# A change to a kernel

A Trainium2 kernel in raw Bass. Each change is traced through the code before it is run; then its result is given, and at the end why.

## The inputs

From the reference program:

~~~python
kernel_name = 'mk_audio_tower_d1_tok_audfeat768_r4_790319'
~~~

The reference program's inputs, by name, type and shape:

~~~text
x: float32 [64, 125, 192]
L0_tok_W_w: float32 [192, 192]
L0_tok_W_b: float32 [192]
L0_tok_b: float32 [192]
L0_tok_V_w: float32 [1, 192]
L0_tok_V_b: float32 [1]
L0_tok_P_w: float32 [192, 192]
L0_tok_P_b: float32 [192]
L0_attn_w_q: float32 [8, 192, 96]
L0_attn_w_k: float32 [8, 192, 96]
L0_attn_w_v: float32 [8, 192, 96]
L0_attn_w_o: float32 [8, 96, 192]
L0_attn_rel_emb: float32 [8, 199, 96, 1]
L0_ffn_gate_weight: float32 [8, 192]
L0_ffn_gate_bias: float32 [8]
L0_ffn_w1: float32 [8, 128, 192]
L0_ffn_w2: float32 [8, 192, 128]
L0_ffn_w3: float32 [8, 128, 192]
L0_ffn_sw1: float32 [128, 192]
L0_ffn_sw2: float32 [192, 128]
L0_ffn_sw3: float32 [128, 192]
~~~

## The kernel

This version passes the check below. Parts that the changes do not touch are left out, as marked.

~~~python
import concourse.bass as bass
from concourse import mybir
from contextlib import ExitStack
FP32 = mybir.dt.float32
F32R = mybir.dt.float32r
ALU = mybir.AluOpType
ACT = mybir.ActivationFunctionType
AX = mybir.AxisListType.X
B, S, D = 64, 125, 192
NP = (S - 4) // 2 + 1
H, DH = 8, 96
E, INTER = 8, 128
GB = 4
NG = B // GB
PAIRS = GB // 2
TT = 2 * NP
GT = GB * NP
DA, DB = 128, D - 128
LO = 64
KS = LO + NP
HP = H // 2
# ... lines 22 to 26 left out
    def at(self, g, k):
        return self.sem, g * self.n + k
# ... lines 29 to 34 left out
def audio_tower_kernel(nc, x, xT, tok_wT, tok_bias, tok_v, tok_vb, tok_pT, tok_pb, wqT, wkT, wvT, wo, rel, gate_w,
# ... lines 36 to 39 left out
    with ctx:
        def sb(name, shape, dt=FP32, where=ctx):
            return where.enter_context(nc.sbuf_tensor(name, shape, dt))
# ... lines 43 to 73 left out
        score_raw, score = sb("score_raw", [S, GB]), sb("score", [S, GB])
        neg_max, max_diag = sb("neg_max", [GB, NP]), sb("max_diag", [GB, GB, NP])
        band = sb("band", [S, GB, NP])
# ... lines 77 to 90 left out
        h2, h2_res = sb("h2", [TT, PAIRS, D]), sb("h2_res", [TT, PAIRS, D])
        st2, mv2, ve2, rs2 = (sb("st2", [TT, PAIRS, 6]), sb("mv2", [TT, PAIRS, 2]), sb("ve2", [TT, PAIRS]),
                              sb("rs2", [TT, PAIRS]))
        xn2 = sb("xn2", [TT, PAIRS, D])
        x2_a = [sb(f"x2_a{n}", [DA, GT], F32R) for n in range(2)]
        x2_b2, x2_blo = sb("x2_b2", [2 * DB, GT], F32R), sb("x2_blo", [DB, GT], F32R)
# ... lines 97 to 104 left out
        cwT = sb("cwT", [40, GT], F32R)
# ... lines 106 to 121 left out
        bank = {n: ctx.enter_context(nc.psum_tensor(f"bank_{n}", [128, 512], FP32))
                for n in ("logit", "probT", "ca", "cb", "up", "gate_up", "s0", "s1")}
# ... lines 124 to 128 left out
        a_mm, a_tanh = signal("a_mm", 2), signal("a_tanh", 2)
        av, sc_raw, sc, scT = signal("av", 1), signal("sc_raw", 1), signal("sc", 1), signal("scT", 1)
        nm, nmd, band_mm, band_in, band_e = (signal(n, 1) for n in ("nm", "nmd", "band_mm", "band_in", "band_e"))
        mix_mm, mix_sb, rden, p_mm2, h1_ok = (signal("mix_mm", 1), signal("mix_sb", 2), signal("rden", 1),
                                              signal("proj_mm", 1), signal("h1_ok", 2))
# ... lines 134 to 137 left out
        x1_mm, x1_hi, x1_lo = signal("x1_mm", 1), signal("x1_hi", 3), signal("x1_lo", 2)
# ... lines 139 to 144 left out
        o_mm, h2_ok, st2_ok, mv2_ok, ve2_ok, rs2_ok, xn2_ok, h2_kept = (
            signal("o_mm", 2), signal("h2_ok", 2), signal("st2_ok", 2), signal("mv2_ok", 2), signal("ve2_ok", 1),
            signal("rs2_ok", 1), signal("xn2_ok", 2), signal("h2_kept", 1))
        x2_mm, x2_hi, x2_lo = signal("x2_mm", 1), signal("x2_hi", 3), signal("x2_lo", 2)
        g_mm, g_th = signal("g_mm", 1), signal("g_th", 1)
        GATE_STEPS = 21
        g_step = signal("g_step", GATE_STEPS)
        cwt_mm, cwt_hi, cwt_lo = signal("cwt_mm", 1), signal("cwt_hi", 1), signal("cwt_lo", 1)
        cw_mm, w_ok = signal("cw_mm", HP), signal("w_ok", HP)
        up_mm, tanh_ok, u_ok, v_ok, hid_hi, hid_lo = (
            signal(n, HP + 1) for n in ("up_mm", "tanh_ok", "u_ok", "v_ok", "hid_hi", "hid_lo"))
        y_mm, out_ok, out_sent = signal("y_mm", 2), signal("out_ok", 2), signal("out_sent", 16)
        def unit(u):
            return (1, slice(E, E + 1)) if u == 0 else (2, slice(2 * u - 2, 2 * u))
        class Section:
            def __init__(self, i, key):
                self.i, self.key = i, key
                self.t, self.a, self.f, self.y = key < NG - 1, 0 <= key < NG, 1 <= key <= NG, key >= 2
                self.tg, self.ag, self.fg, self.yg = i + 1, i, i - 1, i - 2
            def has(self, stage):
                return {"t": self.t, "a": self.a, "f": self.f, "y": self.y}[stage]
            def group(self, stage):
                return {"t": self.tg, "a": self.ag, "f": self.fg, "y": self.yg}[stage]
        LOOP = 3
        def sections(eng, body):
            for i in range(-1, LOOP):
                body(Section(i, i))
            with eng.Fori(LOOP, NG - 2) as i:
                body(Section(i, LOOP))
            for i in range(NG - 2, NG + 2):
                body(Section(i, i))
        UNITS = HP + 1
        USES = {}
        for j in range(GB):
            USES["logit", j] = ("logit", "a", sub_ok, j + 1)
# ... lines 180 to 185 stand in the diff
            USES["gate_up", u] = ("gate_up", "f", v_ok, u + 1)
        USES["o", 1] = ("probT", "a", h2_ok, 2)
# ... lines 188 to 200 stand in the diff
            here = [(sec, u) for u in order[:order.index(name)]]
            before = [(Section(sec.i - 1, sec.key - 1), u) for u in order] if sec.key >= 0 else []
            for where, u in reversed(before + here):
                _, stage, sig, k = USES[u]
                if where.has(stage):
                    pe.wait_ge(*sig.at(where.group(stage), k))
                    return
        def at(name):
            return bank[USES[name][0]]
        UP_CHUNKS = 3
        SMALL_LOADS, LATE_LOADS = 5, 7
        PRODUCTS = [(k, hp, c0, cn) for k in range(2) for hp in range(HP) for c0, cn in ((0, DA), (DA, DB))]
        PREP_BANKS = ["logit", "probT", "ca", "cb", "up", "gate_up"]
        block = ctx.enter_context(nc.Block())
        @block.sync
        def _(sp):
            def load_x(g):
                sp.dma_start(xin_a[:, :], xT[0:DA, bass.ds(g * (GB * S), GB * S)]).then_inc(x_loaded.sem, 16)
                sp.dma_start(xin_b[0:DB, :], xT[DA:D, bass.ds(g * (GB * S), GB * S)]).then_inc(x_loaded.sem, 16)
                sp.dma_start(xin[:, :, :], x[bass.ds(g * GB, GB), :, :].rearrange("b s d -> s b d"))\
                    .then_inc(x_loaded.sem, 16)
            sp.dma_start(ident[:, :], c_ident).then_inc(d_ident, 16)
            load_x(0)
            for dst, src in ((v_row[:, :], tok_v.partition_broadcast(S)), (vb_col[:, :], tok_vb.partition_broadcast(S)),
                             (band_raw[:, :], c_band), (diag_mask[:, :, :], c_diag),
                             (pb_row[:, :], tok_pb.partition_broadcast(TT))):
                sp.dma_start(dst, src).then_inc(d_small, 16)
            sp.dma_start(tp_a[:, :], tok_pT[0:DA, :]).then_inc(d_proj, 16)
            sp.dma_start(tp_b[:, :], tok_pT[DA:D, :]).then_inc(d_proj, 16)
            sp.dma_start(r_up_a[:, 0:E, 0, :], w1T[0:DA]).then_inc(d_up, 16)
            sp.dma_start(r_up_a[:, 0:E, 1, :], w3T[0:DA]).then_inc(d_up, 16)
            sp.dma_start(r_up_a[:, E, 0, :], sw1T[0:DA]).then_inc(d_up, 16)
# ... lines 233 to 241 left out
            def body(s):
                if s.y:
                    sp.wait_ge(*out_ok.at(s.yg, 2))
# ... lines 245 to 249 left out
                if s.t:
                    sp.wait_ge(*xn_hi_ok.at(s.tg, 1))
                    sp.wait_ge(*xn_lo_ok.at(s.tg, 1))
                    if s.a:
                        sp.wait_ge(*cb_mm.at(s.ag, GB))
# ... lines 255 to 264 left out
        def _(pe):
# ... lines 266 to 268 left out
            nc.tensor.transpose(bank["s0"][0:H, 0:2 * NP - 1], rel_sum[:, :], ident[0:2 * NP - 1, 0:2 * NP - 1])\
# ... lines 270 to 282 left out
            def hidden(ex, n, kind, dst):
                for e in range(n):
                    o = dst[:, e * GT:(e + 1) * GT]
                    wa, wl, wb = (w[:, ex + e, kind, :] for w in (up_a[0], up_a[1], up_b))
                    mm(o, wa, x2_a[0][:, :], start=True, stop=False)
                    mm(o, wa, x2_a[1][:, :], start=False, stop=False)
                    mm(o, wl, x2_a[0][:, :], start=False, stop=False)
                    mm(o, wb, x2_b2[:, :], start=False, stop=False)
                    last = mm(o, wb[0:DB], x2_blo[:, :], start=False, stop=True)
                return last
            def out_proj(s, t):
                free(pe, s, ("o", t))
                g = s.ag
# ... lines 296 to 309 left out
            def logits(s, j):
                free(pe, s, ("logit", j))
                if j == 0:
                    pe.wait_ge(*z_lo.at(s.ag, 8))
# ... lines 314 to 325 left out
            def prob_transpose(s, j):
                free(pe, s, ("probT", j))
                pe.wait_ge(*pn_ok.at(s.ag, j + 1))
# ... lines 329 to 333 left out
            def context(s, j):
                if j == 0:
                    pe.wait_ge(*xc_moved.at(s.ag, 96))
                pe.wait_ge(*pt_lo.at(s.ag, j + 1))
                for name, sig, c0, cn in (("ca", ca_mm, 0, DA), ("cb", cb_mm, DA, DB)):
# ... lines 339 to 342 left out
            def token_scores(s, m):
                free(pe, s, ("score", m))
# ... lines 345 to 350 left out
                for e in range(2):
                    o = at(("score", m))[0:S, e * D:(e + 1) * D]
# ... lines 353 to 356 left out
            def experts(s, u, kind):
                if u == 0:
                    if kind == 0:
                        pe.wait_ge(*x2_lo.at(s.fg, 2))
                        free(pe, s, ("up", 0))
                    last = hidden(E, 1, kind, at(("up", 0))[:, kind * GT:(kind + 1) * GT])
                else:
                    name = (("up", u), ("gate_up", u))[kind]
                    free(pe, s, name)
                    last = hidden(2 * u - 2, 2, kind, at(name))
                if kind:
                    last.then_inc(up_mm.sem, 1)
            def spread_weights(s, j):
                free(pe, s, ("cw", j))
                b = at(("cw", j))
                if j == 0:
                    pe.wait_ge(*cwt_lo.at(s.fg, 1))
                for e in range(2):
                    last = mm(b[:, e * GT:(e + 1) * GT], pick[:, 2 * j + e, :], cwT[:, :], start=True, stop=True)
# ... lines 376 to 390 left out
            def x_transpose(s, name, src, sig, g, ready):
                free(pe, s, (name, 0))
                pe.wait_ge(*ready.at(g, 2))
                o = at((name, 0))
                for t in range(PAIRS):
                    nc.tensor.transpose(o[0:DA, t * TT:(t + 1) * TT], src[:, t, 0:DA], ident[0:TT, 0:TT])
                for t in range(PAIRS):
                    last = nc.tensor.transpose(o[0:DB, GT + t * TT:GT + (t + 1) * TT], src[:, t, DA:D],
                                               ident[0:TT, 0:TT])
                last.then_inc(sig.sem, 1)
            def z_tiles(s, n):
                if n == 0:
                    pe.wait_ge(*x1_lo.at(s.tg, 2))
# ... lines 404 to 418 left out
            def weights_transpose(s):
                free(pe, s, ("cwT", 0))
                pe.wait_ge(*g_step.at(s.fg, GATE_STEPS))
                for t in range(PAIRS):
                    last = nc.tensor.transpose(at(("cwT", 0))[0:E, t * TT:(t + 1) * TT], g_cw[:, t, :], ident[0:TT, 0:TT])
                last.then_inc(cwt_mm.sem, 1)
            def score_transpose(s):
                free(pe, s, ("scT", 0))
                pe.wait_ge(*sc.at(s.tg, 1))
                nc.tensor.transpose(at(("scT", 0))[0:GB, 0:S], score[:, :], ident[0:S, 0:S]).then_inc(scT.sem, 1)
            def spread_maxima(s):
                if s.key < 0:
                    pe.wait_ge(p_const, 1)
                free(pe, s, ("band", 0))
                pe.wait_ge(*nmd.at(s.tg, 1))
                o = at(("band", 0))[0:S, 0:GT]
# ... lines 435 to 437 left out
            def mix_windows(s):
                free(pe, s, ("mix", 0))
                pe.wait_ge(*band_e.at(s.tg, 1))
                for c0, cn, o0 in ((0, DA, 0), (DA, DB, GT)):
                    for b in range(GB):
                        mm(at(("mix", 0))[0:cn, o0 + b * NP:o0 + (b + 1) * NP], xin[:, b, c0:c0 + cn], band[:, b, :],
                           start=True, stop=True)
                for t in range(PAIRS):
                    last = mm(at(("mix", 0))[0:TT, 2 * GT + t:2 * GT + t + 1],
                              band[:, 2 * t:2 * t + 2, :].rearrange("p b q -> p (b q)"), ones[0:S, 0:1],
                              start=True, stop=True)
                last.then_inc(mix_mm.sem, 1)
            def token_proj(s):
                free(pe, s, ("proj", 0))
                pe.wait_ge(*mix_sb.at(s.tg, 2))
                if s.key < 0:
                    pe.wait_ge(d_proj, 32)
                for t in range(PAIRS):
                    o, q = at(("proj", 0))[0:TT, t * D:(t + 1) * D], slice(t * TT, (t + 1) * TT)
                    mm(o, mix_a[:, q], tp_a[:, :], start=True, stop=False)
                    last = mm(o, mix_b[:, q], tp_b[:, :], start=False, stop=True)
                last.then_inc(p_mm2.sem, 1)
            def gate_logits(s):
                free(pe, s, ("gate", 0))
                pe.wait_ge(*x2_lo.at(s.fg, 2))
                if s.key == 1:
                    pe.wait_ge(p_lo, 27)
                for t in range(PAIRS):
                    q = slice(t * TT, (t + 1) * TT)
                    last = split_product(nc.tensor, at(("gate", 0))[0:TT, t * E:(t + 1) * E], x2_a[0][:, q],
                                         x2_a[1][:, q], x2_b2[:, q], x2_blo[:, q], gw_a[0][:, :], gw_a[1][:, :],
                                         gw_b[:, :])
                last.then_inc(g_mm.sem, 1)
# ... lines 471 to 484 stand in the diff
                    prob_transpose(s, 0)
                    logits(s, 1)
                if s.f:
                    gate_logits(s)
                if s.a:
                    context(s, 0)
                if s.f:
                    experts(s, 0, 0)
                    experts(s, 0, 1)
                    experts(s, 1, 0)
                if s.t:
                    score_transpose(s)
                if s.key < 0:
                    products(6, 8)
                if s.a:
                    prob_transpose(s, 1)
                    logits(s, 2)
                if s.f:
                    experts(s, 1, 1)
                if s.a:
                    context(s, 1)
                if s.y:
                    down_proj(s, 1)
                if s.t:
                    spread_maxima(s)
                if s.key < 0:
                    products(8, 12)
                if s.a:
                    prob_transpose(s, 2)
                    out_proj(s, 0)
                    logits(s, 3)
                if s.t:
                    mix_windows(s)
                if s.key < 0:
                    products(12, 16)
                if s.f:
                    weights_transpose(s)
                if s.a:
                    context(s, 2)
                if s.t:
                    token_proj(s)
                if s.f:
                    experts(s, 2, 0)
                    experts(s, 2, 1)
                if s.a:
# ... lines 530 to 543 stand in the diff
                    spread_weights(s, 2)
                if s.t:
# ... lines 546 to 552 stand in the diff
                    for n in range(2, 6):
                        z_tiles(s, n)
            sections(pe, body)
        @block.scalar
        def _(ac):
            def copy(out_, in_, scale=1.0):
                return nc.scalar.activation(out_, in_, ACT.Copy, scale=scale)
            ac.dma_start(rel_raw, rel).then_inc(d_rel, 16)
            ac.dma_start(tw_a[:, :], tok_wT[0:DA, :]).then_inc(d_tok, 16)
            ac.dma_start(tw_b[0:DB, :], tok_wT[DA:D, :]).then_inc(d_tok, 16)
            ac.dma_start(tw_b[DB:DB + 2, :], tok_bias).then_inc(d_tok, 16)
            ac.dma_start(rk[:, :, :], wkT).then_inc(d_qk, 16)
            ac.dma_start(rq[:, :, :], wqT).then_inc(d_qk, 16)
            ac.dma_start(rv[:, :, :], wvT).then_inc(d_vo, 16)
            ac.dma_start(ro[:, :, :], wo).then_inc(d_vo, 16)
            ac.dma_start(r_down[:, 0:E, :], w2T).then_inc(d_down, 16)
            ac.dma_start(r_down[:, E, :], sw2T).then_inc(d_down, 16)
            ac.wait_ge(p_relT, 1)
            copy(rel_sumT[:, 0:2 * NP - 1], bank["s0"][0:H, 0:2 * NP - 1]).then_inc(p_relc, 1)
            def product_highs(first, end):
                for n in range(first, end):
                    k, hp, c0, cn = PRODUCTS[n]
                    src = bank[PREP_BANKS[n % 6]][0:cn, 0:2 * D].rearrange("p (h e) -> p h e", h=2)
                    ac.wait_ge(p_mm, n + 1)
                    hs = slice(2 * hp, 2 * hp + 2)
                    if k == 0:
                        dst = (qk_a[0][:, hp] if c0 == 0 else qk_b[0:DB, hp])
                        copy(dst[:, 0:2, :], src[:, :, 0:DA], DH ** -0.5)
                        copy(dst[:, 2, :].rearrange("p (h e) -> p h e", h=2), src[:, :, DA:D], DH ** -0.5)\
                            .then_inc(p_hi, 1)
                    elif c0 == 0:
                        copy(vo_a[0][:, hs, :], src).then_inc(p_hi, 1)
# ... lines 585 to 604 left out
            def prob_hi(s, j):
                ac.wait_ge(*pt_mm.at(s.ag, j + 1))
                if j:
                    ac.wait_ge(*cb_mm.at(s.ag, j))
                elif s.key > 0:
                    ac.wait_ge(*cb_mm.at(s.ag - 1, GB))
# ... lines 611 to 613 left out
            def context_hi(s, j):
                pb = j % 2
                if s.key == 0 and j == 0:
                    ac.wait_ge(p_lo, 23)
                if pb == 0:
                    if j == 2:
                        ac.wait_ge(*o_mm.at(s.ag, j // 2))
                    elif s.key > 0:
                        ac.wait_ge(*o_mm.at(s.ag - 1, 2))
                ac.wait_ge(*ca_mm.at(s.ag, j + 1))
                copy(c_a[0][:, :, pb, :], bank["ca"][:, 0:H * NP].rearrange("p (h q) -> p h q", h=H))\
                    .then_inc(ca_hi.sem, 1)
                ac.wait_ge(*cb_mm.at(s.ag, j + 1))
                src = bank["cb"][0:DB, 0:H * NP].rearrange("p (h two q) -> p h two q", h=HP, two=2)
                for par in range(2):
                    copy(c_b[0][par * DB:(par + 1) * DB, :, pb, :], src[:, :, par, :]).then_inc(cb_hi.sem, 1)
            def hidden_hi(s, j):
                if j:
                    ac.wait_ge(*w_ok.at(s.fg, j))
                else:
                    ac.wait_ge(*v_ok.at(s.fg, 1))
# ... lines 635 to 638 left out
            def gate_tanh(s, j):
                n = unit(j)[0]
                ac.wait_ge(*up_mm.at(s.fg, j + 1))
                if j >= 2:
                    ac.wait_ge(*hid_lo.at(s.fg, j - 1))
                elif s.key > 1:
                    ac.wait_ge(*hid_lo.at(s.fg - 1, UNITS - j))
                nc.scalar.activation(act[j % 2][:, 0:n, :], at(("up", j))[:, 0:n * GT].rearrange("p (e t) -> p e t", e=n),
                                     ACT.Tanh, scale=0.5).then_inc(tanh_ok.sem, 1)
            def score_tanh(s, m):
# ... lines 649 to 651 left out
                elif m == 0:
                    ac.wait_ge(*sc_raw.at(s.tg - 1, 1))
                nc.scalar.activation(tanh_sb[:, 2 * m:2 * m + 2, :],
                                     at(("score", m))[0:S, 0:2 * D].rearrange("p (e d) -> p e d", e=2),
                                     ACT.Tanh)\
                    .then_inc(a_tanh.sem, 1)
            def x_hi(b, sig_mm, sig, g, xa, xb2):
                ac.wait_ge(*sig_mm.at(g, 1))
                copy(xa[0][:, :], b[:, 0:GT]).then_inc(sig.sem, 1)
                copy(xb2[0:DB, :], b[0:DB, GT:2 * GT]).then_inc(sig.sem, 1)
                copy(xb2[DB:2 * DB, :], b[0:DB, GT:2 * GT]).then_inc(sig.sem, 1)
            def z_high(s, n):
                half, kind = n // 3, n % 3
                ac.wait_ge(*z_mm.at(s.tg, n + 1))
                src = at(("z", n))
                if kind < 2:
                    h0 = 4 * half + 2 * kind
                    copy(z_a[0][:, :, h0:h0 + 2, :].rearrange("p b h k -> p h b k"),
                         src[:, 0:2 * GT].rearrange("p (h b k) -> p h b k", h=2, b=GB)).then_inc(z_hi.sem, 1)
                else:
                    for par in range(2):
                        copy(z_b[0:DB, :, 4 * half + par:4 * half + 4:2, :].rearrange("p b h k -> p h b k"),
                             src[par * DB:(par + 1) * DB, 0:2 * GT].rearrange("p (h b k) -> p h b k", h=2, b=GB))\
                            .then_inc(z_hi.sem, 1)
            def prob_exp(s, j):
                ac.wait_ge(*sub_ok.at(s.ag, j + 1))
                nc.scalar.activation(prob[j % 2][:, :, :], prob[j % 2][:, :, :], ACT.Exp).then_inc(exp_ok.sem, 1)
            def norm_halves(s):
                ac.wait_ge(*xn1_ok.at(s.tg, 2))
                if s.key >= 0:
                    ac.wait_ge(*xc_moved.at(s.tg - 1, 96))
                copy(xn_half[0][:, :, :], xn1[:, :, :]).then_inc(xn_hi_ok.sem, 1)
# ... lines 684 to 689 stand in the diff
                    score_tanh(s, 1)
                if s.key < 0:
                    product_highs(0, 6)
                if s.a:
                    if s.f:
# ... lines 695 to 702 stand in the diff
                    context_hi(s, 0)
                if s.f:
                    ac.wait_ge(*g_mm.at(s.fg, 1))
                    if s.key > 1:
                        ac.wait_ge(*g_step.at(s.fg - 1, 1))
                    nc.scalar.activation(g_tanh[:, :], at(("gate", 0))[0:TT, 0:PAIRS * E], ACT.Tanh, scale=0.5)\
                        .then_inc(g_th.sem, 1)
                    gate_tanh(s, 0)
                if s.a:
                    prob_hi(s, 1)
                    prob_exp(s, 2)
                if s.f:
                    gate_tanh(s, 1)
                if s.a:
                    context_hi(s, 1)
                if s.f:
                    if s.y:
                        ac.wait_ge(*y_mm.at(s.yg, 2))
                    hidden_hi(s, 0)
                    if s.y:
                        ac.wait_ge(*out_ok.at(s.yg, 2))
                    else:
                        ac.wait_ge(*h2_ok.at(s.fg, 2))
                    copy(h2_res[:, :, :], h2[:, :, :]).then_inc(h2_kept.sem, 1)
                if s.a:
                    prob_hi(s, 2)
                if s.key < 0:
                    product_highs(6, 8)
                if s.t:
                    ac.wait_ge(*band_in.at(s.tg, 1))
                    nc.scalar.activation(band[:, :, :], band[:, :, :], ACT.Exp).then_inc(band_e.sem, 1)
                if s.key < 0:
                    product_highs(8, 12)
                if s.t:
                    ac.wait_ge(*mix_mm.at(s.tg, 1))
                    if s.key >= 0:
                        ac.wait_ge(*p_mm2.at(s.tg - 1, 1))
                    copy(mix_a[:, :], at(("mix", 0))[:, 0:GT]).then_inc(mix_sb.sem, 1)
                    copy(mix_b[:, :], at(("mix", 0))[0:DB, GT:2 * GT]).then_inc(mix_sb.sem, 1)
                if s.a:
                    prob_exp(s, 3)
                    context_hi(s, 2)
                if s.f:
                    ac.wait_ge(*cwt_mm.at(s.fg, 1))
                    if s.key > 1:
                        ac.wait_ge(*cw_mm.at(s.fg - 1, HP))
                    else:
                        ac.wait_ge(p_fill, 6)
                    copy(cwT[0:E, :], at(("cwT", 0))[0:E, 0:GT]).then_inc(cwt_hi.sem, 1)
                if s.key < 0:
                    product_highs(12, 16)
                    bias_high()
                    up_highs(0, UP_CHUNKS)
                if s.a:
# ... lines 757 to 766 stand in the diff
                    x_hi(at(("x1", 0)), x1_mm, x1_hi, s.tg, x1_a, x1_b2)
                    if s.key < 0:
                        other_highs()
                    norm_halves(s)
                    if s.key < 0:
                        ac.wait_ge(p_lo, 16)
                    z_high(s, 0)
                if s.f:
                    hidden_hi(s, 3)
                if s.t:
                    z_high(s, 1)
                if s.f:
                    gate_tanh(s, 4)
                if s.t:
                    for n in range(2, 6):
                        z_high(s, n)
                if s.f:
                    hidden_hi(s, 4)
            sections(ac, body)
        @block.vector
        def _(ve):
            v = nc.vector
            def low(out_, src, hi):
                return v.tensor_tensor(out_, src, hi.bitcast(FP32), ALU.subtract)
            v.memset(ones[:, :], 1.0).then_inc(p_fill, 1)
            v.memset(minus_half[:, :], -0.5).then_inc(p_fill, 1)
            v.memset(xin_b[DB:DB + 2, :], 1.0).then_inc(p_fill, 1)
            v.memset(probT[32:LO, :].bitcast(FP32), 0.0).then_inc(p_fill, 1)
            v.memset(xc_hi[32:LO, :, :].bitcast(FP32), 0.0)
            v.memset(bias[32:LO, :, :].bitcast(FP32), 0.0).then_inc(p_fill, 1)
            v.memset(cwT[:, :].bitcast(FP32), 0.0).then_inc(p_fill, 1)
# ... lines 798 to 853 left out
            def norm_apply(s, g, src, mv, rs, dst, rs_ok, ok):
                ve.wait_ge(*rs_ok.at(g, 1))
                for t in range(PAIRS):
                    v.tensor_scalar(dst[:, t, :], src[:, t, :], mv[:, t, 0:1], rs[:, t:t + 1], ALU.subtract, ALU.mult)\
                        .then_inc(ok.sem, 1)
            def prob_lo(s, j):
                ve.wait_ge(*pt_hi.at(s.ag, j + 1))
                low(probT[LO:KS, :], bank["probT"][0:NP, 0:H * NP], probT[0:NP, :]).then_inc(pt_lo.sem, 1)
            def context_lo(s, j):
                pb = j % 2
                ve.wait_ge(*ca_hi.at(s.ag, j + 1))
                low(c_a[1][:, :, pb, :], bank["ca"][:, 0:H * NP].rearrange("p (h q) -> p h q", h=H),
                    c_a[0][:, :, pb, :]).then_inc(ca_lo.sem, 1)
                ve.wait_ge(*cb_hi.at(s.ag, 2 * j + 2))
                src = bank["cb"][0:DB, 0:H * NP].rearrange("p (h two q) -> p h two q", h=HP, two=2)
                for par in range(2):
                    p = slice(par * DB, (par + 1) * DB)
                    low(c_b[1][p, :, pb, :], src[:, :, par, :], c_b[0][p, :, pb, :]).then_inc(cb_lo.sem, 1)
            def gate_product(s, j):
                n = unit(j)[0]
                a = act[j % 2][:, 0:n, :].rearrange("p e t -> p (e t)")
                ve.wait_ge(*tanh_ok.at(s.fg, j + 1))
                v.scalar_tensor_tensor(out=a, in0=a, scalar=1.0, in1=at(("up", j))[:, 0:n * GT], op0=ALU.add,
                                       op1=ALU.mult).then_inc(u_ok.sem, 1)
                ve.wait_ge(*u_ok.at(s.fg, j + 1))
# ... lines 879 to 881 left out
            def weigh(s, u):
                a = act[u % 2][:, :, :].rearrange("p e t -> p (e t)")
                ve.wait_ge(*v_ok.at(s.fg, u + 1))
                ve.wait_ge(*cw_mm.at(s.fg, u))
                v.tensor_tensor(a, a, at(("cw", u - 1))[:, 0:2 * GT], ALU.mult).then_inc(w_ok.sem, 1)
            def residual(s, t):
                g = s.ag
# ... lines 889 to 893 left out
                v.tensor_tensor(h2[:, t, :], at(("o", t))[0:TT, 0:D], h1_res[:, t, :], ALU.add).then_inc(h2_ok.sem, 1)
                norm_stats(s, g, t, h2, st2, mv2, h2_ok, st2_ok, mv2_ok)
            def emit(s, t):
# ... lines 897 to 901 left out
                v.tensor_tensor(out_sb[:, t, :], at(("y", t))[0:TT, 0:D], h2_res[:, t, :], ALU.add)\
                    .then_inc(out_ok.sem, 1)
            def x_low(b, sig_hi, sig, g, xa, xb2, xblo):
                ve.wait_ge(*sig_hi.at(g, 3))
                low(xa[1][:, :], b[:, 0:GT], xa[0][:, :]).then_inc(sig.sem, 1)
                low(xblo[:, :], b[0:DB, GT:2 * GT], xb2[0:DB, :]).then_inc(sig.sem, 1)
            def z_low(s, n):
                half, kind = n // 3, n % 3
                src = at(("z", n))
                done = 4 * half + (kind + 1 if kind < 2 else 4)
                ve.wait_ge(*z_hi.at(s.tg, done))
                if kind < 2:
                    h0 = 4 * half + 2 * kind
                    low(z_a[1][:, :, h0:h0 + 2, :].rearrange("p b h k -> p h b k"),
                        src[:, 0:2 * GT].rearrange("p (h b k) -> p h b k", h=2, b=GB),
                        z_a[0][:, :, h0:h0 + 2, :].rearrange("p b h k -> p h b k")).then_inc(z_lo.sem, 1)
                else:
                    for par in range(2):
                        hs = slice(4 * half + par, 4 * half + 4, 2)
                        low(z_b[DB:2 * DB, :, hs, :].rearrange("p b h k -> p h b k"),
                            src[par * DB:(par + 1) * DB, 0:2 * GT].rearrange("p (h b k) -> p h b k", h=2, b=GB),
                            z_b[0:DB, :, hs, :].rearrange("p b h k -> p h b k")).then_inc(z_lo.sem, 1)
            def choose_steps(s):
                g = s.fg
# ... lines 926 to 956 left out
                for n, step in enumerate(all_steps()):
                    if n == 0:
                        ve.wait_ge(*g_th.at(g, 1))
# ... lines 960 to 965 left out
            def logit_max(s, j):
                lg = bank["logit"][0:NP, 0:H * NP].rearrange("p (h k) -> p h k", h=H)
                ve.wait_ge(*l_mm.at(s.ag, j + 1))
                v.tensor_reduce(row_max[:, :], lg, axis=AX, op=ALU.max).then_inc(mx_ok.sem, 1)
                ve.wait_ge(*mx_ok.at(s.ag, j + 1))
                if j >= 2:
                    ve.wait_ge(*pt_mm.at(s.ag, j - 1))
                elif s.key > 0:
                    ve.wait_ge(*pt_mm.at(s.ag - 1, j + 3))
                v.tensor_tensor(prob[j % 2][:, :, :], lg, row_max[:, :].unsqueeze(2).to_broadcast([NP, H, NP]),
                                ALU.subtract).then_inc(sub_ok.sem, 1)
            def prob_sum(s, j):
                ve.wait_ge(*exp_ok.at(s.ag, j + 1))
                v.tensor_reduce(row_sum[:, :], prob[j % 2][:, :, :], axis=AX, op=ALU.add).then_inc(sum_ok.sem, 1)
                ve.wait_ge(*sum_ok.at(s.ag, j + 1))
                if j:
                    ve.wait_ge(*pn_ok.at(s.ag, j))
                elif s.key > 0:
                    ve.wait_ge(*pn_ok.at(s.ag - 1, GB))
                v.reciprocal(row_rec[:, :], row_sum[:, :]).then_inc(rec_ok.sem, 1)
            def score_sum(s):
                ve.wait_ge(*av.at(s.tg, 1))
                v.tensor_reduce(score_raw[:, :], tanh_sb[:, :, :], axis=AX, op=ALU.add).then_inc(sc_raw.sem, 1)
                ve.wait_ge(*sc_raw.at(s.tg, 1))
                v.tensor_scalar(score[:, :], score_raw[:, :], vb_col[:, 0:1], None, ALU.add).then_inc(sc.sem, 1)
            def window_max(s):
                ve.wait_ge(*scT.at(s.tg, 1))
                win = bass.AP(at(("scT", 0)), 0, [[512, GB], [2, NP], [1, 4]])
                v.tensor_reduce(neg_max[:, :], win, axis=AX, op=ALU.max, negate=True).then_inc(nm.sem, 1)
                ve.wait_ge(*nm.at(s.tg, 1))
                v.tensor_tensor(max_diag[:, :, :], diag_mask[:, :, :],
                                neg_max[:, :].unsqueeze(1).to_broadcast([GB, GB, NP]), ALU.mult).then_inc(nmd.sem, 1)
            def band_exponent(s):
                ve.wait_ge(*band_mm.at(s.tg, 1))
                v.tensor_tensor(band[:, :, :], at(("band", 0))[0:S, 0:GT].rearrange("p (b q) -> p b q", b=GB),
                                score[:, :].unsqueeze(2).to_broadcast([S, GB, NP]), ALU.add).then_inc(band_in.sem, 1)
            def body(s):
                steps = choose_steps(s) if s.f else iter(())
# ... lines 1004 to 1021 stand in the diff
                if s.key < 0:
                    product_lows(0, 4)
                if s.t:
                    score_sum(s)
                if s.key < 0:
                    product_lows(4, 6)
                if s.a:
                    prob_sum(s, 1)
                if s.a:
                    context_lo(s, 0)
                if s.f:
                    gate_product(s, 0)
                gate(1)
                if s.a:
                    prob_lo(s, 1)
                gate(1)
                if s.a:
                    logit_max(s, 2)
                gate(2)
                if s.t:
                    window_max(s)
                if s.key < 0:
                    product_lows(6, 8)
                gate(1)
                if s.a:
                    prob_sum(s, 2)
                gate(2)
                if s.f:
                    gate_product(s, 1)
                gate(1)
                if s.a:
                    context_lo(s, 1)
                if s.y:
                    emit(s, 1)
                gate(3)
                if s.a:
                    prob_lo(s, 2)
                gate(2)
# ... lines 1060 to 1063 left out
                gate(GATE_STEPS)
# ... lines 1065 to 1067 left out
                    logit_max(s, 3)
                if s.t:
                    ve.wait_ge(*mix_sb.at(s.tg, 2))
                    v.reciprocal(band_rden[:, :], at(("mix", 0))[0:TT, 2 * GT:2 * GT + PAIRS]).then_inc(rden.sem, 1)
                if s.a:
                    prob_sum(s, 3)
                    context_lo(s, 2)
                if s.f:
                    ve.wait_ge(*cwt_hi.at(s.fg, 1))
                    low(cwT[32:32 + E, :], at(("cwT", 0))[0:E, 0:GT], cwT[0:E, :]).then_inc(cwt_lo.sem, 1)
                if s.key < 0:
                    product_lows(12, 16)
                    bias_low()
                if s.t:
                    ve.wait_ge(*p_mm2.at(s.tg, 1))
                    ve.wait_ge(*rden.at(s.tg, 1))
                    if s.key >= 0:
                        ve.wait_ge(*h1_kept.at(s.tg - 1, 1))
                    for t in range(PAIRS):
                        v.scalar_tensor_tensor(out=h1[:, t, :], in0=at(("proj", 0))[0:TT, t * D:(t + 1) * D],
                                               scalar=band_rden[:, t:t + 1], in1=pb_row[:, :], op0=ALU.mult,
                                               op1=ALU.add).then_inc(h1_ok.sem, 1)
                if s.t:
                    for t in range(PAIRS):
                        norm_stats(s, s.tg, t, h1, st1, mv1, h1_ok, st1_ok, mv1_ok)
                    norm_eps(s, s.tg, mv1, ve1, mv1_ok, ve1_ok)
                if s.a:
                    prob_lo(s, 3)
                if s.f:
                    gate_product(s, 2)
                if s.t:
                    if s.key >= 0:
# ... lines 1100 to 1110 stand in the diff
                    x_low(at(("x1", 0)), x1_hi, x1_lo, s.tg, x1_a, x1_b2, x1_blo)
                if s.a:
                    residual(s, 1)
                    norm_eps(s, s.ag, mv2, ve2, mv2_ok, ve2_ok)
                if s.f:
                    weigh(s, 3)
                if s.t:
                    z_low(s, 0)
                    if s.key < 0:
                        up_lows(0, 2)
                    z_low(s, 1)
                if s.f:
# ... lines 1123 to 1130 stand in the diff
        @block.gpsimd
        def _(po):
            p = nc.gpsimd
            for dst, src in ((flip_raw[:, :], c_flip), (pick_raw[:, :, :], c_pick),
                             (lt4[:, :], c_lt4.partition_broadcast(TT)), (lt8[:, :], c_lt8.partition_broadcast(TT)),
                             (gb_row[:, :], gate_b.partition_broadcast(TT)),
                             (gw_raw_a[:, :], gate_w[0:DA, :]), (gw_raw_b[:, :], gate_w[DA:D, :])):
                po.dma_start(dst, src).then_inc(d_late, 16)
            po.wait_ge(d_small, 16 * SMALL_LOADS)
            def inv_sqrt(g, ve_ok, veps, rs, ok):
                po.wait_ge(*ve_ok.at(g, 1))
                p.tensor_tensor(rs[:, :], veps[:, :], minus_half[:, :], ALU.pow).then_inc(ok.sem, 1)
            def hidden_lo(s, j):
                n, es = unit(j)
                po.wait_ge(*hid_hi.at(s.fg, j + 1))
                p.tensor_tensor(hid[1][:, es, :], act[j % 2][:, 0:n, :], hid[0][:, es, :].bitcast(FP32),
                                ALU.subtract).then_inc(hid_lo.sem, 1)
            def body(s):
                for j in range(GB):
                    if s.a:
                        po.wait_ge(*rec_ok.at(s.ag, j + 1))
                        q = prob[j % 2][:, :, :]
                        p.tensor_tensor(q, q, row_rec[:, :].unsqueeze(2).to_broadcast([NP, H, NP]), ALU.mult)\
                            .then_inc(pn_ok.sem, 1)
                    if s.t and j == 0:
                        po.wait_ge(*a_tanh.at(s.tg, 2))
                        p.tensor_tensor(tanh_sb[:, :, :], tanh_sb[:, :, :],
                                        v_row[:, :].unsqueeze(1).to_broadcast([S, GB, D]), ALU.mult).then_inc(av.sem, 1)
                    if s.f and j == 2:
                        hidden_lo(s, 0)
                if s.t:
                    inv_sqrt(s.tg, ve1_ok, ve1, rs1, rs1_ok)
# ... lines 1163 to 1165 left out
                if s.a:
                    inv_sqrt(s.ag, ve2_ok, ve2, rs2, rs2_ok)
# ... lines 1168 to 1177 left out
def kernel(x, L0_tok_W_w, L0_tok_W_b, L0_tok_b, L0_tok_V_w, L0_tok_V_b, L0_tok_P_w, L0_tok_P_b, L0_attn_w_q,
# ... lines 1179 to 1189 left out
    band = np.where((off >= 0) & (off < 4), 0.0, -1e30).astype(np.float32)
# ... lines 1191 to 1198 left out
    arrays = {
# ... lines 1200 to 1210 left out
        "c_ident": ident, "c_band": put(np.tile(band, (1, GB))), "c_diag": put(diag), "c_flip": flip, "c_pick": pick,
# ... lines 1212 to 1221 left out
~~~

## The check

Each version is built for the chip and then run in the instruction-level simulator with its race detector on. The run must end, and the outputs must be finite and agree with the reference within bounds. A version can fail by a data race, a semaphore race, a deadlock, NaN or inf, wrong values, a read of memory that it has not written, or a refusal by the build. The simulator fills memory that was never written with NaN and refuses most reads of bytes that still belong to an earlier tile.

## Change 1, to the kernel above

~~~diff
--- before.py
+++ after.py
@@ -180,6 +180,8 @@
             USES["probT", j] = ("probT", "a", pt_lo, j + 1)
             USES["ca", j] = ("ca", "a", ca_lo, j + 1)
             USES["cb", j] = ("cb", "a", cb_lo, 2 * (j + 1))
+            if j == 1:
+                USES["o", 0] = ("cb", "a", h2_ok, 1)
         USES["up", 0] = ("gate_up", "f", v_ok, 1)
         for u in range(1, UNITS):
             USES["up", u] = ("logit" if u == 3 else "up", "f", u_ok, u + 1)
@@ -188,13 +190,12 @@
         for n, (b, k) in enumerate([("logit", 1), ("ca", 2), ("probT", 4), ("cb", 5), ("gate_up", 6), ("up", 8)]):
             USES["z", n] = (b, "t", z_lo, k)
         for name, b, stage, sig, k in [
-                (("score", 0), "s0", "t", a_tanh, 1), (("score", 1), "s1", "t", a_tanh, 2),
-                (("y", 0), "s0", "y", out_ok, 1), (("x2", 0), "s1", "f", x2_lo, 2), (("gate", 0), "s1", "f", g_th, 1),
-                (("scT", 0), "s0", "t", nm, 1), (("y", 1), "s0", "y", out_ok, 2), (("band", 0), "s1", "t", band_in, 1),
-                (("o", 0), "s0", "a", h2_ok, 1), (("mix", 0), "s1", "t", rden, 1), (("cwT", 0), "s0", "f", cwt_lo, 1),
-                (("cw", 0), "s0", "f", w_ok, 1), (("proj", 0), "s1", "t", h1_ok, 2), (("cw", 1), "s0", "f", w_ok, 2),
-                (("x1", 0), "s1", "t", x1_lo, 2), (("cw", 2), "s0", "f", w_ok, 3),
-                (("cw", 3), "s1", "f", w_ok, 4)]:
+                (("score", 0), "s0", "t", a_tanh, 1), (("x2", 0), "s1", "f", x2_lo, 2),
+                (("score", 1), "s1", "t", a_tanh, 2), (("y", 0), "s0", "y", out_ok, 1), (("gate", 0), "s1", "f", g_th, 1),
+                (("scT", 0), "s0", "t", nm, 1), (("y", 1), "s1", "y", out_ok, 2), (("band", 0), "s0", "t", band_in, 1),
+                (("mix", 0), "s1", "t", rden, 1), (("cwT", 0), "s0", "f", cwt_lo, 1), (("cw", 0), "s0", "f", w_ok, 1),
+                (("proj", 0), "s1", "t", h1_ok, 2), (("cw", 1), "s0", "f", w_ok, 2), (("x1", 0), "s1", "t", x1_lo, 2),
+                (("cw", 2), "s0", "f", w_ok, 3), (("cw", 3), "s1", "f", w_ok, 4)]:
             USES[name] = (b, stage, sig, k)
         def free(pe, sec, name):
             order = [u for u in USES if USES[u][0] == USES[name][0]]
@@ -471,14 +472,14 @@
             def body(s):
                 if s.t:
                     token_scores(s, 0)
+                if s.f:
+                    x_transpose(s, "x2", xn2, x2_mm, s.fg, xn2_ok)
                 if s.a:
                     logits(s, 0)
                 if s.t:
                     token_scores(s, 1)
                 if s.key < 0:
                     products(0, 6)
-                if s.f:
-                    x_transpose(s, "x2", xn2, x2_mm, s.fg, xn2_ok)
                 if s.y:
                     down_proj(s, 0)
                 if s.a:
@@ -530,14 +531,16 @@
                     prob_transpose(s, 3)
                 if s.f:
                     spread_weights(s, 0)
+                    experts(s, 3, 0)
                 if s.a:
                     context(s, 3)
                 if s.f:
-                    experts(s, 3, 0)
                     experts(s, 3, 1)
                     spread_weights(s, 1)
                 if s.t:
                     x_transpose(s, "x1", xn1, x1_mm, s.tg, xn1_ok)
+                if s.f:
+                    experts(s, 4, 0)
                 if s.a:
                     out_proj(s, 1)
                 if s.f:
@@ -546,7 +549,6 @@
                     z_tiles(s, 0)
                     z_tiles(s, 1)
                 if s.f:
-                    experts(s, 4, 0)
                     experts(s, 4, 1)
                     spread_weights(s, 3)
                 if s.t:
@@ -684,6 +686,8 @@
             def body(s):
                 if s.t:
                     score_tanh(s, 0)
+                if s.f:
+                    x_hi(at(("x2", 0)), x2_mm, x2_hi, s.fg, x2_a, x2_b2)
                 if s.a:
                     prob_exp(s, 0)
                 if s.t:
@@ -695,8 +699,6 @@
                         ac.wait_ge(*h2_ok.at(s.fg, 2))
                     ac.wait_ge(*h1_ok.at(s.ag, 2))
                     copy(h1_res[:, :, :], h1[:, :, :]).then_inc(h1_kept.sem, 1)
-                if s.f:
-                    x_hi(at(("x2", 0)), x2_mm, x2_hi, s.fg, x2_a, x2_b2)
                 if s.a:
                     prob_hi(s, 0)
                     prob_exp(s, 1)
@@ -757,10 +759,10 @@
                     prob_hi(s, 3)
                 if s.f:
                     gate_tanh(s, 2)
+                if s.a:
+                    context_hi(s, 3)
+                if s.f:
                     hidden_hi(s, 1)
-                if s.a:
-                    context_hi(s, 3)
-                if s.f:
                     gate_tanh(s, 3)
                     hidden_hi(s, 2)
                 if s.t:
@@ -1004,18 +1006,16 @@
                 def gate(n):
                     for _ in range(n):
                         next(steps, None)
-                if s.f:
-                    norm_apply(s, s.fg, h2, mv2, rs2, xn2, rs2_ok, xn2_ok)
                 if s.a:
                     logit_max(s, 0)
+                if s.f:
+                    x_low(at(("x2", 0)), x2_hi, x2_lo, s.fg, x2_a, x2_b2, x2_blo)
                 if s.key == 0:
                     other_lows()
                 if s.a:
                     prob_sum(s, 0)
                 if s.y:
                     emit(s, 0)
-                if s.f:
-                    x_low(at(("x2", 0)), x2_hi, x2_lo, s.fg, x2_a, x2_b2, x2_blo)
                 if s.a:
                     prob_lo(s, 0)
                     logit_max(s, 1)
@@ -1100,11 +1100,10 @@
                         ve.wait_ge(*xn_lo_ok.at(s.tg - 1, 1))
                         ve.wait_ge(*xn_hi_ok.at(s.tg - 1, 1))
                     norm_apply(s, s.tg, h1, mv1, rs1, xn1, rs1_ok, xn1_ok)
+                if s.a:
+                    context_lo(s, 3)
                 if s.f:
                     weigh(s, 1)
-                if s.a:
-                    context_lo(s, 3)
-                if s.f:
                     weigh(s, 2)
                     gate_product(s, 3)
                 if s.t:
@@ -1123,8 +1122,13 @@
                     gate_product(s, 4)
                     weigh(s, 4)
                 if s.t:
-                    for n in range(2, 6):
-                        z_low(s, n)
+                    z_low(s, 2)
+                    z_low(s, 3)
+                if s.a:
+                    norm_apply(s, s.ag, h2, mv2, rs2, xn2, rs2_ok, xn2_ok)
+                if s.t:
+                    z_low(s, 4)
+                    z_low(s, 5)
                 if s.key < 0:
                     up_lows(2, UP_CHUNKS)
             sections(ve, body)
~~~

### Trace

1. Hunks in order:
   - USES: ("o",0) moves from bank s0 to cb, inserted between ("cb",1) and ("cb",2).
   - Table: s0 now holds score0, y0, scT, band, cwT, cw0, cw1, cw2. s1 now holds x2, score1, gate, y1, mix, proj, x1, cw3.
   - PE: the x2 transpose moves before `logits(s, 0)` and `token_scores(s, 1)`.
   - PE: `experts(s, 3, 0)` moves before `context(s, 3)`, and `experts(s, 4, 0)` before `out_proj(s, 1)` (two hunks).
   - ACT: `x_hi` for x2 moves up behind `score_tanh(s, 0)` (two hunks).
   - ACT: `context_hi(s, 3)` moves before `hidden_hi(s, 1)`.
   - DVE: `norm_apply` of group fg leaves the section head, and `x_low` for x2 moves up.
   - DVE: `context_lo(s, 3)` moves before `weigh(s, 1)`.
   - DVE: `norm_apply` of group ag is placed between `z_low(s, 3)` and `z_low(s, 4)`.

2. `free` waits only on the nearest earlier user of the bank in dict order, so dict order must equal PE order.
   - s0 on PE: scores 0, down_proj 0, score_transpose, spread_maxima, weights_transpose, spread 0, 1, 2. This matches.
   - s1 on PE: x2, scores 1, gate_logits, down_proj 1, mix, proj, x1, spread 3. This matches.
   - cb on PE: context 0, context 1, out_proj 0, context 2, context 3, z 3. The insertion at `if j == 1` gives cb0, cb1, o0, cb2, cb3, and z is added later. This matches too.

3. Do sections with missing stages break the chain?
   - Key -1 (only t): scT looks back past y0 to score0, `a_tanh` 1. Mix looks back past y1 and gate to score1.
   - Key 1 (t, a, f): x2 looks into section 0 and finds x1, `x1_lo` 2.
   - Middle key 3: x2 finds cw3, `w_ok` 4 of fg-1. y1 finds gate, `g_th`. Mix finds y1, `out_ok` 2.
   - Key NG (f, y): cwT skips band and scT and finds y0, `out_ok` 1.
   - Key NG+1 (only y): y0 finds cw2 and y1 finds cw3 of section NG.

   Each predecessor was itself waited for by its successor, so one wait is enough.

4. Bank cb with ("o",0). out_proj 0 waits `cb_lo` 4, which DVE raises after its own reads and after ACT's `cb_hi`. That removes a PE/ACT/DVE collision on cb. `residual` reads `at(("o", t))`, so it follows the move. context 2 waits `h2_ok` 1. The body of out_proj and the call `residual(s, 0)` are in left-out lines. The printed DVE order puts `context_lo(s, 2)` after `logit_max(s, 3)`. The old cwT on s0 also waited on `h2_ok` 1 before context 2 on PE whenever a was present, so the new wait asks for nothing that the earlier PE order did not already need at that point. The cb groups before out_proj are finished, so clearing `has_written` bits for the bank destroys no open sum.

5. x2 moved up: can it form a cycle?
   - PE needs `xn2_ok.at(fg, 2)`, now raised at the end of the previous DVE section.
   - ACT: `score_tanh(s, 0)` needs only scores 0, then x_hi needs `x2_mm`.
   - DVE: `logit_max(s, 0)` needs logits 0, which PE issues right after x2; then x_low needs `x2_hi` 3.
   - PE scores 1 waits `x2_lo` 2. ACT has already run x_hi, and DVE needs nothing from scores 1 before x_low.

   No cycle forms. ACT's `prob_exp(s, 0)` follows and needs `sub_ok` 1, already raised.

6. Does the earlier x_hi overwrite x2_a[0] or x2_b2 while the last group's experts read them? x_hi waits `x2_mm`, incremented by a transpose that PE issues after experts(4,1) of the previous section. The Trainium skill's TensorE page states that matmuls complete in program order. x_low then waits for x_hi. The operands stay ordered.

7. `norm_apply(s, s.ag, h2, ...)`. Old guard: f, keys 1..NG with group i-1. New guard: a, keys 0..NG-1 with group i. Groups 0..NG-1 are each written exactly once, before the x2 transpose of the next section.
   - WAR on xn2 (single buffer): the transpose of group fg reads it in this section. DVE's x_low has waited `x2_hi` 3, which came after `x2_mm`.
   - RAW: `rs2_ok.at(g, 1)` comes from gpsimd after `ve2_ok`, raised by `norm_eps(s, s.ag, ...)` earlier on DVE. Its internal mv2 wait is left out.
   - h2 is next rewritten by the following section's residual, whose waits are left out. The next rs2 write needs the next `ve2_ok`, later on DVE.

8. Can DVE stall at `rs2_ok`? Gpsimd reaches inv_sqrt of ag after the four pn steps, the `av` product (which waits `a_tanh` 2 of tg), `hidden_lo(s, 0)`, inv_sqrt of tg and three unseen lines. `ve1_ok` and `rec_ok` are raised earlier on DVE. The unseen lines stood before the same inv_sqrt in the passing kernel; whether they need z_low 4 or 5 cannot be read, but nothing printed links a gpsimd operand to z. The PE z tiles 4 and 5 precede the next section and need no xn2. No printed dependency closes a cycle.

9. Removed waits: the old norm_apply at the section head gave DVE a `rs2_ok` wait before `logit_max(s, 0)`. DVE now passes that wait in the previous section, so everything after still has it.

10. context 3 block.
    - PE: spread 0, experts(3,0) with free on ("logit",3), `sub_ok` 4 (DVE `logit_max(s, 3)`, much earlier), context 3, experts(3,1) with `v_ok` 3, spread 1 with `w_ok` 1.
    - ACT: gate_tanh 2 needs `up_mm` 3 and `hid_lo` 1; context_hi 3 needs `ca_mm` and `cb_mm` 4; hidden_hi 1 needs `w_ok` 1.
    - DVE: gate_product 2, norm_apply h1, context_lo 3 (needs `ca_hi` 4, `cb_hi` 8), weigh 1 (needs `cw_mm` 1).

    ACT reaches context_hi 3 without needing weigh 1, and weigh 1 follows. No circle. The spread 1 wait is met because PE has already issued context 3.

11. WAR on c_a[..][pb=1]: context_hi 3 overwrites the j=1 data read by out_proj 0. ACT waited `o_mm.at(ag, 1)` at context_hi 2, ahead of it. The low part follows through `ca_hi`/`cb_hi`.

12. experts(4,0): free on ("up",4) finds ("up",2), `u_ok` 3, from gate_product 2, before norm_apply of h1 on DVE. The x1 transpose just before it already needs that norm. The next up-bank user is z 5, after experts(4,1), and it waits `u_ok` 5. kind 0 raises no `up_mm`, so the counts are unchanged. gate_tanh 4 still waits `up_mm` 5. z 0 waits `u_ok` 4 on logit, gate_product 3, which depends on experts(3,1), already issued.

13. y1 on s1: ACT's gate tanh read ends at `g_th` before down_proj 1. DVE `emit(s, 1)` comes before band_exponent's region and before PE's mix, whose free takes `out_ok` 2. `emit(s, 1)` needs only down_proj 1, ahead of mix on PE. band on s0 takes `nm`, and PE also waits `nmd`.

14. Weighing. No fault was found. The riskiest new access is the early write of xn2, closed by `ve.wait_ge(*sig_hi.at(g, 3))` in x_low. The next is out_proj in cb, closed by `cb_lo` 4 before it and `h2_ok` 1 after it. Residual doubt lies in the unseen gpsimd lines, out_proj and `residual(s, 0)`. The forecast is a pass.

Verdict before the run: it passes the check (chance of passing: 87 in 100).

### Result

The version passed the check.

## Why change 1 passed

A near version deadlocked:

~~~text
DeadlockException: Deadlock detected!
simulate(): machine quiescent with 35 timeline(s) still parked — deadlock:
  core 0 I-102: parked on SemWait { wait: SyncWait { sync_type: semaphore, id: 132, ant_name: Some("mix_mm"), wait_mode: sem_ge_imm, wait_value: Some(3), wait_reg: None }, receive_overhead_ns: 0 }
  core 0 I-3448: parked on SemWait { wait: SyncWait { sync_type: semaphore, id: 121, ant_name: Some("a_mm"), wait_mode: sem_ge_imm, wait_value: Some(6), wait_reg: None }, receive_overhead_ns: 8 }
[cut]
~~~

From that version to this one:

~~~diff
--- before.py
+++ after.py
@@ -687,4 +687,6 @@
                 if s.t:
                     score_tanh(s, 0)
+                if s.f:
+                    x_hi(at(("x2", 0)), x2_mm, x2_hi, s.fg, x2_a, x2_b2)
                 if s.a:
                     prob_exp(s, 0)
@@ -698,6 +700,4 @@
                     ac.wait_ge(*h1_ok.at(s.ag, 2))
                     copy(h1_res[:, :, :], h1[:, :, :]).then_inc(h1_kept.sem, 1)
-                if s.f:
-                    x_hi(at(("x2", 0)), x2_mm, x2_hi, s.fg, x2_a, x2_b2)
                 if s.a:
                     prob_hi(s, 0)
@@ -1009,4 +1009,6 @@
                 if s.a:
                     logit_max(s, 0)
+                if s.f:
+                    x_low(at(("x2", 0)), x2_hi, x2_lo, s.fg, x2_a, x2_b2, x2_blo)
                 if s.key == 0:
                     other_lows()
@@ -1015,6 +1017,4 @@
                 if s.y:
                     emit(s, 0)
-                if s.f:
-                    x_low(at(("x2", 0)), x2_hi, x2_lo, s.fg, x2_a, x2_b2, x2_blo)
                 if s.a:
                     prob_lo(s, 0)
~~~

The tight spot is bank `s1`. `("x2", 0)` now stands before `("score", 1)`, so on PE `token_scores(s, 1)` must wait for `x2_lo` 2. Everything that raises it has to run without score 1.

In this version ACT issues `x_hi(at(("x2", 0)), ...)` before `score_tanh(s, 1)`, and DVE issues `x_low` straight after `logit_max(s, 0)`. PE has already issued the x2 transpose and `logits(s, 0)`, so the chain runs through.

The near version kept `x_hi` after `score_tanh(s, 1)`. ACT then waits for `a_mm`, PE for `x2_lo`, and `x_low` for `x_hi`. With `signal("a_mm", 2)`, value 6 is group 2, second product. That is section key 1, the first with both f and t, so the message fits exactly. The parked `mix_mm` 3 is also group 2 and is likely a follower; its waiting line is not identified.

The DVE move matters too. From key 2, the old order put `emit(s, 0)` before `x_low`, while PE issues `down_proj(s, 0)` after `token_scores(s, 1)`. That likely closes a second cycle (not run alone; emit's waits are left out).

The deciding rule comes from the code: `free` waits on the previous user of the bank, and each engine meets its waits in program order.

On a chip. No chip run of this version is shown, and a pass in the simulator leaves that open.

The trace in hindsight. The forecast was right. Step 5 decided it: it walked PE, ACT and DVE around x2 and score 1 and found that "DVE needs nothing from scores 1 before x_low".

Step 4 is false in "whenever a was present": the old cwT wait needs f, and section key 0 has a without f. There the wait for `h2_ok` 1 before context 2 is new. `residual(s, 0)` must raise it without context 2; its place is left out, and the pass settles that it does so in the simulator.

Step 5 is also too strong in "`score_tanh(s, 0)` needs only scores 0": for m 0 the printed `elif` adds a wait for `sc_raw` of group tg-1. DVE issues that in the section before, in `score_sum`, so the walk still holds.

Step 14 ranks the xn2 write as riskiest, while the near version broke at step 5's spot. Steps 4, 7, 8 and 13 rested on left-out lines (out_proj, `residual(s, 0)`, the mv2 wait, gpsimd lines, the place of band_exponent). The pass shows no deadlock or race there in the simulator.

To carry over. When a bank's user order is changed so that one product must wait for another's drain, check on every draining engine that the drain is issued before any wait on the product now held back or on a product that PE issues after it, starting with the first section where both stages are active.
